# A change to a kernel

A Trainium2 kernel in Tile for eight cores. Each change is traced through the code before it is run; then its result is given, and at the end why.

## The inputs

From the reference program:

~~~python
kernel_name = 'mk_flamingo_gated_d1_seqx_r4_ca9f71'
~~~

The reference program's inputs, by name, type and shape, before any split over the cores:

~~~text
x: bfloat16 [4, 512, 256]
ctx_512: bfloat16 [4, 1601, 128]
g_xattn: bfloat16 [1]
g_ffn: bfloat16 [1]
L0_xattn_Wk: bfloat16 [256, 256]
L0_xattn_bk: bfloat16 [256]
L0_xattn_Wq: bfloat16 [256, 256]
L0_xattn_bq: bfloat16 [256]
L0_xattn_Wv: bfloat16 [256, 256]
L0_xattn_bv: bfloat16 [256]
L0_xattn_Wck: bfloat16 [128, 256]
L0_xattn_bck: bfloat16 [256]
L0_xattn_Wcq: bfloat16 [256, 256]
L0_xattn_bcq: bfloat16 [256]
L0_xattn_Wcv: bfloat16 [128, 256]
L0_xattn_bcv: bfloat16 [256]
L0_xattn_Wp: bfloat16 [256, 256]
L0_xattn_bp: bfloat16 [256]
L0_ffn_sg: bfloat16 [704, 256]
L0_ffn_su: bfloat16 [704, 256]
L0_ffn_sd: bfloat16 [256, 704]
L0_ffn_rg: bfloat16 [7, 704, 256]
L0_ffn_ru: bfloat16 [7, 704, 256]
L0_ffn_rd: bfloat16 [7, 256, 704]
L0_ffn_wr: bfloat16 [7, 256]
L0_ffn_rb: bfloat16 [7]
~~~

## The kernel

This version passes the check below.

~~~python
from concourse import mybir
import concourse.bass as bass
from concourse.masks import make_identity
from concourse.kernels.custom_comms.mesh import tile_mesh_allgather_device
BF = mybir.dt.bfloat16
F32 = mybir.dt.float32
F16 = mybir.dt.float16
U32 = mybir.dt.uint32
I32 = mybir.dt.int32
AF = mybir.ActivationFunctionType
OP = mybir.AluOpType
PSUM = bass.MemoryType.PSUM
T = 512
C = 256
CC = 128
S = 1601
NCH = 13
SP = NCH * 128
NEG = -1.0e30
S_LOW, S_HIGH = 1.0e-25, 1.0e30
I = 704
E = 7
EPS = 1e-5
WIDE = 272
MOFF = [0, 128, 256, 384, 512, 576]
def input_shard_spec():
    b = ("core_a", "core_b")
    return {"x": (b, None, None), "ctx_512": (b, None, None)}
def kernel(tc, ins, outs):
    nc = tc.nc
    v, sc, gp, te, sy = nc.vector, nc.scalar, nc.gpsimd, nc.tensor, nc.sync
    x = ins["x"][0]
    ctx = ins["ctx_512"][0]
    W = {k[9:]: a[:] for k, a in ins.items() if k.startswith("L0_xattn_")}
    Fw = {k[7:]: a[:] for k, a in ins.items() if k.startswith("L0_ffn_")}
    out = outs[0][:]
    par_v = nc.vector.partition_id() % 2
    import contextlib
    with contextlib.ExitStack() as st:
        def pool(name, bufs, space=None):
            kw = {"space": space} if space else {}
            return st.enter_context(tc.tile_pool(name=name, bufs=bufs, **kw))
        cp = pool("const", 1)
        wp = pool("work", 2)
        pp = pool("probs", 4)
        hp = pool("hid", 4)
        psS = pool("psS", 2, PSUM)
        psV = pool("psV", 1, PSUM)
        psG = pool("psG", 2, PSUM)
        psD = pool("psD", 1, PSUM)
        def ct(shape, dt, name):
            return cp.tile(shape, dt, name=name)
        flow = []
        def run(gen):
            for _ in gen:
                pass
        made = {}
        def once(shape, dt, name):
            if name not in made:
                made[name] = ct(shape, dt, name)
            return made[name]
        xp = ct([128, 2, 2, C], BF, "xp")
        sy.dma_start(out=xp[:], in_=x.rearrange("(a p two) c -> p a two c", two=2, p=128))
        ctxT = ct([128, 1, SP], BF, "ctxT")
        sy.dma_start(out=ctxT[:, :, 0:1600], in_=ctx[0:1600, :], transpose=True)
        v.memset(ctxT[:, :, 1600:SP], 0.0)
        sy.dma_start(out=ctxT[:, 0, 1600:1601], in_=ctx[1600:1601, :].rearrange("a c -> c a"))
        xa = ct([128, 4, C], BF, "xa")
        sy.dma_start(out=xa[:], in_=x.rearrange("(a p) c -> p a c", p=128))
        def load_w(eng, name, k):
            t = ct([128, k, C], BF, "w_" + name)
            eng.dma_start(out=t[:], in_=W[name].rearrange("(k p) o -> p k o", p=128))
            return t
        bcol = ct([128, 4, 2], BF, "bcol")
        def load_b(eng, i, n):
            eng.dma_start(out=bcol[:, i, :], in_=W[n].rearrange("(k p) -> p k", p=128))
        Wck = load_w(sc, "Wck", 1)
        Wcq = load_w(sc, "Wcq", 2)
        load_b(sc, 0, "bcq")
        Wcv = load_w(sc, "Wcv", 1)
        Wk = load_w(sy, "Wk", 2)
        Wv = load_w(sy, "Wv", 2)
        Wq = load_w(sy, "Wq", 2)
        Wp = load_w(sy, "Wp", 2)
        identf = ct([128, 128], F32, "identf")
        ident = ct([128, 128], F16, "ident")
        half = ct([128, 4], F32, "halfc")
        hm = ct([128, 8, 1], F16, "hm")
        hmf = ct([128, 8], F32, "hmf")
        m2 = ct([128, 2, 64], BF, "m2")
        mask = ct([128, 1, 64], BF, "mask")
        Vc = ct([128, NCH, 16, 17], F16, "Vc")
        Vs = ct([128, 4, 16, 17], F16, "Vs")
        pz = ct([128, 8, 128], BF, "pz")
        bcolf = ct([128, 4, 2], F32, "bcolf")
        xo = ct([128, 2, C], BF, "xo")
        ho = ct([128, 2, C], F16, "ho")
        hoT = ct([128, 2, 256], F16, "hoT")
        KcT = ct([128, 2, SP], F16, "KcT")
        Qc = ct([128, 2, 2, 8, 128], F16, "Qc")
        Qs = ct([128, 2, 2, 8, 128], F16, "Qs")
        gT, uT, dT = [], [], []
        for e in range(E + 1):
            g_s = Fw["sg"] if e == 0 else Fw["rg"][e - 1]
            u_s = Fw["su"] if e == 0 else Fw["ru"][e - 1]
            d_s = Fw["sd"] if e == 0 else Fw["rd"][e - 1]
            g = ct([128, 2, I], BF, f"gT{e}")
            u = ct([128, 2, I], BF, f"uT{e}")
            d = ct([128, 6, C], BF, f"dT{e}")
            sy.dma_start(out=g[:], in_=g_s, transpose=True)
            sy.dma_start(out=u[:], in_=u_s, transpose=True)
            sy.dma_start(out=d[:, 0:5, :], in_=d_s[:, 0:640], transpose=True)
            sy.dma_start(out=d[:, 5:6, :], in_=d_s[:, 576:704], transpose=True)
            gT.append(g)
            uT.append(u)
            dT.append(d)
        def rstd_of(var, n):
            r = wp.tile([128, n], F32, name="rstd")
            ve = wp.tile([128, n], F32, name="ve")
            v.tensor_scalar(ve[:], var, EPS, None, OP.add)
            gp.tensor_tensor(r[:], ve[:], half[:, 0:n], OP.pow)
            return r
        def layernorm(dst, src, n):
            mv = wp.tile([128, n, 2], F32, name=f"mv{n}")
            for i in range(n):
                bs = wp.tile([128, 6], F32, name="bs")
                v.bn_stats(bs[:], src[:, i, :])
                v.bn_aggr(mv[:, i, :], bs[:])
            r = rstd_of(mv[:, :, 1], n)
            for i in range(n):
                v.tensor_scalar(dst[:, i, :], src[:, i, :], mv[:, i, 0:1], r[:, i:i + 1],
                                OP.subtract, OP.mult)
        def mask_heads(eng, Q, g, a, qb, h0, h1):
            n = h1 - h0
            return eng.tensor_tensor(Q[:, g, a, h0:h1], qb[:, a:a + 1, :].to_broadcast([128, n, 128]),
                              hm[:, h0:h1].to_broadcast([128, n, 128]), OP.mult)
        def queries(Q, Wx, bi, g, pool=psG, tag="gu"):
            ps = pool.tile([128, 512], F32, name="psq", tag=tag)
            for k in range(2):
                te.matmul(ps[:, 0:256], lhsT=Wx[:, k, 128 * g:128 * g + 128], rhs=hoT[:, k, :],
                          start=(k == 0), stop=(k == 1))
            qb = wp.tile([128, 2, 128], F16, name="qb")
            v.tensor_scalar(qb[:, 0], ps[:, 0:128], bcolf[:, bi, g:g + 1], None, OP.add)
            mask_heads(v, Q, g, 0, qb, 0, 4)
            done = mask_heads(v, Q, g, 0, qb, 4, 8).ins
            v.tensor_scalar(qb[:, 1], ps[:, 128:256], bcolf[:, bi, g:g + 1], None, OP.add)
            mask_heads(gp, Q, g, 1, qb, 0, 8)
            return done
        def value_pair(j, eng):
            ps = psG.tile([128, 512], F32, name="psv", tag="gu")
            n = min(2, NCH - j)
            for i in range(n):
                te.matmul(ps[:, 256 * i:256 * i + 256], lhsT=ctxT[:, 0, 128 * (j + i):128 * (j + i) + 128],
                          rhs=Wcv[:, 0, :], start=True, stop=True)
            r = 65 if j == 12 else 128
            src = ps[0:r, 0:256 * n].rearrange("p (j h d) -> p (j h) d", j=n, h=16)
            dst = Vc[0:r, j:j + n, :, 0:16].rearrange("p j h d -> p (j h) d")
            if eng is sc:
                sc.copy(dst, src)
            else:
                v.tensor_copy(dst, src)
        ET = mybir.EngineType
        with tc.manual_schedule(engines={ET.DVE, ET.PE, ET.Pool, ET.Activation}):
            make_identity(nc, identf[:])
            gp.memset(hmf[:], 1.0)
            gp.affine_select(out=hmf[:], in_=hmf[:], compare_op=OP.is_ge, fill=0.0, base=0,
                             pattern=[[-16, 8]], channel_multiplier=1)
            gp.affine_select(out=hmf[:], in_=hmf[:], compare_op=OP.is_ge, fill=0.0, base=15,
                             pattern=[[16, 8]], channel_multiplier=-1)
            v.memset(half[:], -0.5)
            v.memset(m2[:], 1.0)
            gp.affine_select(out=m2[:], in_=m2[:], compare_op=OP.is_ge, fill=0.0, base=0,
                             pattern=[[1, 2], [2, 64]], channel_multiplier=-1)
            v.memset(Vc[:, 0:12, :, 16:17], 1.0)
            v.memset(Vc[:, 12, :, :], 0.0)
            v.memset(Vc[0:65, 12, :, 16:17], 1.0)
            v.memset(Vs[:, :, :, 16:17], 1.0)
            v.tensor_copy(ident[:], identf[:])
            v.tensor_copy(hm[:, :, 0], hmf[:])
            for j in range(0, SP, 1024):
                ps = psS.tile([128, 1024], F32, name="psk0", tag="s")
                n = min(1024, SP - j)
                for i in range(0, n, 512):
                    w = min(512, n - i)
                    te.matmul(ps[:, i:i + w], lhsT=Wck[:, 0, 0:128], rhs=ctxT[:, 0, j + i:j + i + w],
                              start=True, stop=True)
                sc.copy(KcT[:, 0, j:j + n], ps[:, 0:n])
            value_pair(0, sc)
            value_pair(2, sc)
            v.tensor_copy(xo[:].unsqueeze(2), xp[:, :, bass.ds(par_v, 1), :])
            layernorm(ho, xo, 2)
            pts = [psD.tile([128, 1024], F16, name="pt0", tag="d"), psV.tile([128, 1024], F16, name="pt1", tag="pv")]
            for i in range(2):
                for k in range(2):
                    te.transpose(pts[k][:, 128 * i:128 * i + 128], ho[:, i, 128 * k:128 * k + 128], ident[:])
            for k in range(2):
                v.tensor_copy(hoT[:, k, :], pts[k][:, 0:256])
            v.tensor_copy(bcolf[:, 0:1], bcol[:, 0:1])
            begun = queries(Qc, Wcq, 0, 0, psD, "d")
            value_pair(4, sc)
            v.memset(pz[:], 0.0)
        rest = tc.issue_after(begun)
        rest.__enter__()
        v.tensor_copy(mask[:], m2[:, bass.ds(par_v, 1), :])
        mk = ct([128, 2, 128], BF, "mk")
        v.memset(mk[:, 0, 64:128], 0.0)
        v.memset(mk[:, 1, 0:64], NEG)
        v.tensor_scalar(mk[:, 0, 0:64], mask[:, 0, :], 1.0, -NEG, OP.subtract, OP.mult)
        v.tensor_copy(mk[:, 1, 64:128], mk[:, 0, 0:64])
        identb = ct([128, 128], BF, "identb")
        v.tensor_copy(identb[:], identf[:])
        ones = ct([128, 128], BF, "ones")
        v.memset(ones[:], 1.0)
        iota8 = ct([128, 8], F32, "iota8")
        gp.iota(iota8[:], pattern=[[1, 8]], base=0, channel_multiplier=0,
                allow_small_or_imprecise_dtypes=True)
        def cross_keys():
            for j in range(0, SP, 512):
                n = min(512, SP - j)
                ps = psG.tile([128, 512], F32, name="psk", tag="gu")
                te.matmul(ps[:, 0:n], lhsT=Wck[:, 0, 128:256], rhs=ctxT[:, 0, j:j + n], start=True, stop=True)
                v.tensor_copy(KcT[:, 1, j:j + n], ps[:, 0:n])
                yield
        load_b(gp, 1, "bq")
        load_b(gp, 2, "bv")
        load_b(gp, 3, "bcv")
        brow = ct([128, C], BF, "brow")
        gp.dma_start(out=brow[:], in_=W["bp"].partition_broadcast(128))
        gts = ct([128, 2], BF, "gts")
        gp.dma_start(out=gts[:, 0:1], in_=ins["g_xattn"][:].partition_broadcast(128))
        gp.dma_start(out=gts[:, 1:2], in_=ins["g_ffn"][:].partition_broadcast(128))
        rbb = ct([128, E], BF, "rbb")
        gp.dma_start(out=rbb[:], in_=Fw["rb"].partition_broadcast(128))
        wr = ct([128, C], BF, "wr")
        gp.memset(wr[:], 0.0)
        gp.dma_start(out=wr[0:E, :], in_=Fw["wr"])
        KsT = ct([128, 2, 512], F16, "KsT")
        haT = ct([128, 2, 512], F16, "haT")
        tg = ct([128, 2], F32, "tg")
        tgq = ct([128, 1], F32, "tgq")
        tgh = ct([128, 1], F32, "tgh")
        xb = ct([128, 2, C], F32, "xb")
        wrT = ct([128, 2, 8], F32, "wrT")
        def self_keys(g):
            ps = psG.tile([128, 512], F32, name="psks", tag="gu")
            for k in range(2):
                te.matmul(ps[:], lhsT=Wk[:, k, 128 * g:128 * g + 128], rhs=haT[:, k, :],
                          start=(k == 0), stop=(k == 1))
            v.tensor_copy(KsT[:, g, :], ps[:])
        def setup():
            value_pair(6, v)
            yield
            ha = ct([128, 4, C], F16, "ha")
            layernorm(ha, xa, 4)
            value_pair(8, v)
            yield
            for k in range(2):
                pt = psG.tile([128, 1024], F16, name="pt", tag="gu")
                for i in range(4):
                    te.transpose(pt[:, 128 * i:128 * i + 128], ha[:, i, 128 * k:128 * k + 128], ident[:])
                v.tensor_copy(haT[:, k, :], pt[:, 0:512])
                yield
            v.tensor_copy(bcolf[:, 1:4], bcol[:, 1:4])
            queries(Qs, Wq, 1, 0)
            yield
            value_pair(10, v)
            yield
            self_keys(0)
            value_pair(12, v)
            yield
            for j in range(4):
                ps = psG.tile([128, 512], F32, name="psvs", tag="gu")
                for k in range(2):
                    te.matmul(ps[:, 0:256], lhsT=haT[:, k, 128 * j:128 * j + 128], rhs=Wv[:, k, :],
                              start=(k == 0), stop=(k == 1))
                v.tensor_copy(Vs[:, j, :, 0:16], ps[:, 0:256].rearrange("p (h d) -> p h d", h=16))
                yield
            queries(Qc, Wcq, 0, 1)
            yield
            for _ in cross_keys():
                yield
            queries(Qs, Wq, 1, 1)
            self_keys(1)
            yield
            sc.activation(tg[:], gts[:], AF.Tanh)
            v.tensor_scalar(tgq[:], tg[:, 1:2], 0.25, None, OP.mult)
            v.tensor_scalar(tgh[:], tg[:, 1:2], 0.5, None, OP.mult)
            bvs = ct([128, 2, 1], F16, "bvs")
            v.tensor_tensor(bvs[:], bcolf[:, 2, :].unsqueeze(2), bcolf[:, 3, :].unsqueeze(2), OP.add)
            bvr = ct([128, 2, 128], F16, "bvr")
            v.tensor_copy(bvr[:], bvs[:].to_broadcast([128, 2, 128]))
            psb = psD.tile([128, 512], F32, name="psb", tag="d")
            for k in range(2):
                te.matmul(psb[:, 0:256], lhsT=bvr[:, k, :], rhs=Wp[:, k, :], start=(k == 0), stop=(k == 1))
            bpf = ct([128, C], F32, "bpf")
            v.tensor_tensor(bpf[:], psb[:, 0:256], brow[:], OP.add)
            for a in range(2):
                v.scalar_tensor_tensor(xb[:, a, :], bpf[:], tg[:, 0:1], xo[:, a, :], OP.mult, OP.add)
            yield
            wrf = ct([128, C], F32, "wrf")
            v.tensor_copy(wrf[:], wr[:])
            pt = psD.tile([128, 512], F32, name="ptw", tag="d")
            for k in range(2):
                te.transpose(pt[:, 128 * k:128 * k + 128], wrf[:, 128 * k:128 * k + 128], identf[:])
            v.tensor_copy(wrT[:], pt[:, 0:256].rearrange("p (k t) -> p k t", k=2)[:, :, 0:8])
        def attention(between, finish):
            todo = []
            for a in range(2):
                for g in range(2):
                    blocks = [(0, j) for j in range(NCH)]
                    blocks[11:11] = [(1, j) for j in range(2 * a + 2)]
                    todo += [(a, g, s, j, i == 0, i == len(blocks) - 1) for i, (s, j) in enumerate(blocks)]
            fifo = []
            pvs = {}
            oks = {}
            yTs = {0: [], 1: []}
            for n in range(len(todo) + 2):
                if n < len(todo):
                    a, g, s, j, _, _ = todo[n]
                    K, Q = (KcT, Qc) if s == 0 else (KsT, Qs)
                    part = s == 1 and j == 2 * a + 1
                    diag = s == 1 and j >= 2 * a
                    ps = psS.tile([128, 1024], F32, name="pss", tag="s")
                    if part:
                        te.matmul(ps[:, 0:512], lhsT=K[:, g, 128 * j:128 * j + 128],
                                  rhs=Q[:, g, a, :, 64:128], start=True, stop=True)
                        P = pz
                        sc.activation(P[:, :, 64:128], ps[:, 0:512].rearrange("p (h q) -> p h q", h=8),
                                      AF.Exp, scale=0.25)
                        v.tensor_tensor(P[:, :, 64:128], P[:, :, 64:128], mask[:].to_broadcast([128, 8, 64]), OP.mult)
                    else:
                        for i in range(2):
                            te.matmul(ps[:, 512 * i:512 * i + 512], lhsT=K[:, g, 128 * j:128 * j + 128],
                                      rhs=Q[:, g, a, 4 * i:4 * i + 4, :], start=True, stop=True)
                        P = pp.tile([128, 8, 128], BF, name="P")
                        sc.activation(P[:], ps[:].rearrange("p (h q) -> p h q", h=8), AF.Exp, scale=0.25)
                        if diag:
                            v.tensor_tensor(P[:, :, 0:64], P[:, :, 0:64], mask[:].to_broadcast([128, 8, 64]), OP.mult)
                    fifo.append(P)
                if n >= 2:
                    a, g, s, j, first, last = todo[n - 2]
                    V = Vc if s == 0 else Vs
                    P = fifo.pop(0)
                    if first:
                        pvs[g] = psV.tile([128, 512], F32, name="pv", tag="pv")
                    pvv = pvs[g][:, 0:272].rearrange("p (s h d) -> p s h d", s=2, h=8)
                    for h in range(8):
                        te.matmul(pvv[:, s, h, :], lhsT=P[:, h, :], rhs=V[:, j, 8 * g + h, :],
                                  start=(first and h == 0), stop=(last and h == 7), skip_group_check=True)
                    if last:
                        sums = wp.tile([128, 2, 8, 1], F32, name="sums")
                        v.tensor_copy(sums[:], pvv[:, :, :, 16:17])
                        rc = wp.tile([128, 2, 8, 1], F32, name="rc")
                        v.reciprocal(rc[:], sums[:])
                        tr = normalise(a, g, pvv, rc, yTs[a])
                        next(tr)
                        if g == 0:
                            oks[a] = wp.tile([128, 2], F32, name="ok")
                        sm = wp.tile([128, 2, 8, 1], F32, name="sm")
                        v.tensor_scalar(sm[:], sums[:], S_LOW, None, OP.is_gt)
                        v.scalar_tensor_tensor(sm[:], sums[:], S_HIGH, sm[:], OP.is_lt, OP.mult)
                        v.tensor_reduce(oks[a][:, g:g + 1], sm[:].rearrange("p s h o -> p (s h o)"),
                                        mybir.AxisListType.X, OP.min)
                        flow.append(tr)
                        if g == 1:
                            flow.append(finish(a, yTs[a], oks[a]))
                if n < len(todo) + 1:
                    between(n)
        def flag_of(a, ok):
            okb = wp.tile([128, 2], BF, name="okb")
            v.tensor_copy(okb[:], ok[:])
            ps = psG.tile([128, 512], F32, name="psok", tag="gu")
            te.matmul(ps[:, 0:2], lhsT=ones[:], rhs=okb[:], start=True, stop=True)
            bad = ct([128, 2], I32, f"bad{a}")
            v.tensor_scalar(bad[:], ps[:, 0:2], 127.5, None, OP.is_lt)
            v.tensor_tensor(bad[:, 0:1], bad[:, 0:1], bad[:, 1:2], OP.max)
            return bad
        def normalise(a, g, pvv, rc, yT, pool=psD, tag="d"):
                yt = wp.tile([128, 2, 8, 16], F32, name="yt")
                v.tensor_tensor(yt[:], pvv[:, :, :, 0:16], rc[:].to_broadcast([128, 2, 8, 16]), OP.mult)
                y = wp.tile([128, 8, 16], F16, name="y")
                v.tensor_tensor(y[:], yt[:, 0], yt[:, 1], OP.add)
                yield
                pt = pool.tile([128, 1024], F16, name="pty", tag=tag)
                te.transpose(pt[:, 0:128], y[:].rearrange("p h d -> p (h d)"), ident[:])
                if len(yT) == g:
                    yT.append(ct([128, 128], F16, f"yT{a}{g}"))
                v.tensor_copy(yT[g][:], pt[:, 0:128])
        def safe_attention(a, yT):
            nself = 128 * (2 * a + 2)
            mb_ = wp.tile([128, 2, 512], F32, name="mb")
            gp.memset(mb_[:], 0.0)
            gp.affine_select(out=mb_[:], in_=mb_[:], compare_op=OP.is_ge, fill=NEG, base=256 * a,
                             pattern=[[1, 2], [-1, 512]], channel_multiplier=2)
            mq = wp.tile([128, 1, 512], F32, name="mq")
            v.tensor_copy(mq[:], mb_[:, bass.ds(par_v, 1), :])
            for g in range(2):
                mx = wp.tile([128, 2, 8, 4], F32, name="mx")
                v.memset(mx[:], 3.0 * NEG)
                for h in range(8):
                    for c, j in enumerate(range(0, 1600, 512)):
                        n = min(512, S - j)
                        ps = psG.tile([128, 512], F32, name="psm", tag="gu")
                        te.matmul(ps[:, 0:n], lhsT=Qc[:, g, a, h, :], rhs=KcT[:, g, j:j + n], start=True, stop=True)
                        v.tensor_reduce(mx[:, 0, h, c:c + 1], ps[:, 0:n], mybir.AxisListType.X, OP.max)
                    ps = psG.tile([128, 512], F32, name="psm", tag="gu")
                    te.matmul(ps[:, 0:nself], lhsT=Qs[:, g, a, h, :], rhs=KsT[:, g, 0:nself], start=True, stop=True)
                    ms = wp.tile([128, 512], F32, name="ms")
                    v.tensor_tensor(ms[:, 0:nself], ps[:, 0:nself], mq[:, 0, 0:nself], OP.add)
                    v.tensor_reduce(mx[:, 1, h, 0:1], ms[:, 0:nself], mybir.AxisListType.X, OP.max)
                m = wp.tile([128, 2, 8], F32, name="m")
                v.tensor_reduce(m[:], mx[:], mybir.AxisListType.X, OP.max)
                md = wp.tile([128, 2, 8, 128], BF, name="md")
                for s in range(2):
                    for h in range(8):
                        v.tensor_scalar(md[:, s, h, :], ident[:], m[:, s, h:h + 1], -1.0, OP.mult, OP.mult)
                pv = psD.tile([128, 512], F32, name="pvs", tag="d")
                pvv = pv[:, 0:272].rearrange("p (s h d) -> p s h d", s=2, h=8)
                blocks = [(0, j) for j in range(NCH)] + [(1, j) for j in range(2 * a + 2)]
                for bi, (s, j) in enumerate(blocks):
                    K, V, Q = (KcT, Vc, Qc) if s == 0 else (KsT, Vs, Qs)
                    diag = s == 1 and j >= 2 * a
                    ps = psS.tile([128, 1024], F32, name="pss", tag="s")
                    for i in range(2):
                        o = ps[:, 512 * i:512 * i + 512]
                        te.matmul(o, lhsT=K[:, g, 128 * j:128 * j + 128], rhs=Q[:, g, a, 4 * i:4 * i + 4, :],
                                  start=True, stop=False)
                        te.matmul(o, lhsT=ones[:], rhs=md[:, s, 4 * i:4 * i + 4, :], start=False, stop=not diag)
                        if diag:
                            d = j - 2 * a
                            te.matmul(o, lhsT=identb[:], rhs=mk[:, d:d + 1, :].to_broadcast([128, 4, 128]),
                                      start=False, stop=True)
                    P = pp.tile([128, 8, 128], BF, name="P")
                    sc.activation(P[:], ps[:].rearrange("p (h q) -> p h q", h=8), AF.Exp, scale=0.25)
                    for h in range(8):
                        te.matmul(pvv[:, s, h, :], lhsT=P[:, h, :], rhs=V[:, j, 8 * g + h, :],
                                  start=(bi == 0 and h == 0), stop=(bi == len(blocks) - 1 and h == 7),
                                  skip_group_check=True)
                rc = wp.tile([128, 2, 8, 1], F32, name="rc")
                v.reciprocal(rc[:], pvv[:, :, :, 16:17])
                run(normalise(a, g, pvv, rc, yT, psG, "gu"))
        res = [ct([128, WIDE], BF, "res0"), ct([128, C], BF, "res1")]
        def post(a, yT, st):
            ps = psD.tile([128, 512], F32, name="psp", tag="d")
            for k in range(2):
                te.matmul(ps[:, 0:256], lhsT=yT[k][:], rhs=Wp[:, k, :], start=(k == 0), stop=(k == 1))
            acc = once([128, 1, C], F32, f"acc{a}")
            v.scalar_tensor_tensor(acc[:, 0, :], ps[:, 0:256], tg[:, 0:1], xb[:, a, :], OP.mult, OP.add)
            mv = wp.tile([128, 2], F32, name="mv")
            bs = wp.tile([128, 6], F32, name="bs")
            v.bn_stats(bs[:], acc[:, 0, :])
            v.bn_aggr(mv[:], bs[:])
            r = rstd_of(mv[:, 1:2], 1)
            h2 = wp.tile([128, C], F16, name="h2")
            v.tensor_scalar(h2[:], acc[:, 0, :], mv[:, 0:1], r[:], OP.subtract, OP.mult)
            yield
            yield
            yield
            pt = psD.tile([128, 1024], F16, name="pth", tag="d")
            for k in range(2):
                te.transpose(pt[:, 128 * k:128 * k + 128], h2[:, 128 * k:128 * k + 128], ident[:])
            h2T = once([128, 2, 128], F16, f"h2T{a}")
            v.tensor_copy(h2T[:], pt[:, 0:256].rearrange("p (k t) -> p k t", k=2))
            st.update(acc=acc, h2T=h2T, mv=mv, r=r)
            yield
        def route(a, st, gate):
            acc, mv, r = st["acc"], st["mv"], st["r"]
            h2 = wp.tile([128, C], F32, name="h2f")
            v.tensor_scalar(h2[:], acc[:, 0, :], mv[:, 0:1], r[:], OP.subtract, OP.mult)
            yield
            pt = psD.tile([128, 512], F32, name="ptf", tag="d")
            for k in range(2):
                te.transpose(pt[:, 128 * k:128 * k + 128], h2[:, 128 * k:128 * k + 128], identf[:])
            h2Tf = wp.tile([128, 2, 128], F32, name="h2Tf")
            v.tensor_copy(h2Tf[:], pt[:, 0:256].rearrange("p (k t) -> p k t", k=2))
            yield
            ps = psD.tile([128, 512], F32, name="psl", tag="d")
            for k in range(2):
                te.matmul(ps[:, 0:8], lhsT=h2Tf[:, k, :], rhs=wrT[:, k, :], start=(k == 0), stop=(k == 1))
            lg = wp.tile([128, 8], F32, name="lg")
            v.memset(lg[:, 7:8], -3.0e38)
            v.tensor_tensor(lg[:, 0:E], ps[:, 0:E], rbb[:], OP.add)
            top = wp.tile([128, 8], F32, name="top")
            v.max(top[:], lg[:])
            ix = wp.tile([128, 8], U32, name="ix")
            v.max_index(ix[:], top[:], lg[:])
            ixf = wp.tile([128, 2], F32, name="ixf")
            v.tensor_copy(ixf[:], ix[:, 0:2])
            dl = wp.tile([128, 1], F32, name="dl")
            v.tensor_tensor(dl[:], top[:, 0:1], top[:, 1:2], OP.subtract)
            th = wp.tile([128, 1], F32, name="th")
            sc.activation(th[:], dl[:], AF.Tanh, scale=0.5)
            w2 = wp.tile([128, 2], F32, name="w2")
            v.tensor_scalar(w2[:, 0:1], th[:], 1.0, gate[:], OP.add, OP.mult)
            v.tensor_scalar(w2[:, 1:2], th[:], -1.0, gate[:], OP.mult, OP.mult)
            v.tensor_tensor(w2[:, 1:2], w2[:, 1:2], gate[:], OP.add)
            o1 = wp.tile([128, 8], F32, name="o1")
            v.tensor_scalar(o1[:], iota8[:], ixf[:, 0:1], w2[:, 0:1], OP.is_equal, OP.mult)
            o2 = wp.tile([128, 8], F32, name="o2")
            v.tensor_scalar(o2[:], iota8[:], ixf[:, 1:2], w2[:, 1:2], OP.is_equal, OP.mult)
            we = once([128, 8], F32, f"we{a}")
            st.update(we=we, routed=v.tensor_tensor(we[:], o1[:], o2[:], OP.add).ins)
            yield
        def ffn_early(a, acc, h2T, we, routed):
            for e in range(E + 1):
                with tc.issue_after(routed):
                    v.memset(dT[e][0:64, 5, :], 0.0)
                hb = hp.tile([128, 6, 128], BF, name="hb")
                for m in range(0, 6, 2):
                    gu = psG.tile([128, 2, 2, 128], F32, name="gu", tag="gu")
                    for q, wt in enumerate((gT[e], uT[e])):
                        for r in range(2):
                            o = MOFF[m + r]
                            for k in range(2):
                                te.matmul(gu[:, q, r, :], lhsT=wt[:, k, o:o + 128], rhs=h2T[:, k, :],
                                          start=(k == 0), stop=(k == 1))
                    t = hp.tile([128, 2, 128], BF, name="t")
                    sc.activation(t[:], gu[:, 0], AF.Tanh, scale=0.5)
                    p = hp.tile([128, 2, 128], BF, name="p")
                    v.scalar_tensor_tensor(p[:], t[:], 1.0, gu[:, 0], OP.add, OP.mult)
                    v.tensor_tensor(hb[:, m:m + 2, :], p[:], gu[:, 1], OP.mult)
                    yield
                dn = psD.tile([128, 512], F32, name="dn", tag="d")
                for m in range(6):
                    te.matmul(dn[:, 0:256], lhsT=hb[:, m, :], rhs=dT[e][:, m, :], start=(m == 0), stop=(m == 5))
                w = tgh[:] if e == 0 else we[:, e - 1:e]
                dst = res[a][:, 0:C] if e == E else acc[:, 0, :]
                v.scalar_tensor_tensor(dst, dn[:, 0:256], w, acc[:, 0, :], OP.mult, OP.add)
                yield
        def ffn_late(a, acc, h2T, we):
            def down(e, hb):
                dn = (psD if e % 2 else psV).tile([128, 512], F32, name="dnb", tag="d" if e % 2 else "pv")
                for m in range(6):
                    te.matmul(dn[:, 0:256], lhsT=hb[:, m, :], rhs=dT[e][:, m, :], start=(m == 0), stop=(m == 5))
                    if m == 2:
                        yield
                w = tg[:, 1:2] if e == 0 else we[:, e - 1:e]
                dst = res[a][:, 0:C] if e == E else acc[:, 0, :]
                v.scalar_tensor_tensor(dst, dn[:, 0:256], w, acc[:, 0, :], OP.mult, OP.add)
                yield
            prev = iter(())
            for e in range(E + 1):
                hb = hp.tile([128, 6, 128], BF, name="hb")
                for m in range(0, 6, 3):
                    gu = psS.tile([128, 2, 4, 128], F32, name="gub", tag="s")
                    for q, wt in enumerate((gT[e], uT[e])):
                        for r in range(3):
                            o = MOFF[m + r]
                            for k in range(2):
                                te.matmul(gu[:, q, r, :], lhsT=wt[:, k, o:o + 128], rhs=h2T[:, k, :],
                                          start=(k == 0), stop=(k == 1))
                    t = hp.tile([128, 3, 128], BF, name="tb")
                    sc.activation(t[:], gu[:, 0, 0:3], AF.Silu)
                    v.tensor_tensor(hb[:, m:m + 3, :], t[:], gu[:, 1, 0:3], OP.mult)
                    next(prev, None)
                prev = down(e, hb)
            for _ in prev:
                pass
        ov = out.rearrange("b (a p two) c -> a p b (two c)", two=2, p=128)
        def share(a, name):
            every = ct([128, 8, WIDE if a == 0 else C], BF, f"every{a}{name}")
            tile_mesh_allgather_device(tc, every[:], res[a][:], "R p f -> S p R f",
                                       replica_groups=[list(range(8))])
            if a == 0:
                o4 = out.rearrange("b (a p two) c -> a p b two c", two=2, p=128)[0]
                for b in range(4):
                    (sy if b % 2 else sc).dma_start(out=o4[:, b], in_=every[:, 2 * b:2 * b + 2, 0:C])
            else:
                ev = every[:].rearrange("p (b two) c -> p b (two c)", two=2)
                sy.dma_start(out=ov[a, :, 0:2], in_=ev[:, 0:2])
                sc.dma_start(out=ov[a, :, 2:4], in_=ev[:, 2:4])
            return every
        pieces = setup()
        for _ in range(4):
            next(pieces)
        rest.__exit__(None, None, None)
        state = {}
        def finish(a, yT, ok):
            st = state[a] = {"y": yT}
            if a == 0:
                run(pieces)
            for _ in post(a, yT, st):
                yield
                if a == 1:
                    next(state["early"], None)
            if a == 1:
                run(state["early"])
            st["bad"] = flag_of(a, ok)
            yield
            yield from route(a, st, tgh if a else tgq)
            if a == 0:
                v.tensor_copy(res[0][:, C:WIDE], st["bad"][:, 0:1].to_broadcast([128, WIDE - C]))
                state["early"] = ffn_early(0, st["acc"], st["h2T"], st["we"], st["routed"])
        def between(n):
            if flow:
                if next(flow[0], None) is None and not flow[0].gi_frame:
                    flow.pop(0)
            if 0 not in state:
                next(pieces, None)
                if n < 8:
                    next(pieces, None)
            elif "early" in state and n % 8:
                next(state["early"], None)
        attention(between, finish)
        for gen in flow:
            run(gen)
        badA, yA = state[0]["bad"], state[0]["y"]
        badB, yB = state[1]["bad"], state[1]["y"]
        acc, h2T, we, routed = (state[1][k] for k in ("acc", "h2T", "we", "routed"))
        bad = ct([128, 2], I32, "bad")
        v.tensor_tensor(bad[:, 0:1], badA[:, 0:1], badB[:, 0:1], OP.max)
        with tc.issue_after(routed):
            again = share(0, "first")
        anyA = ct([128, 1], F32, "anyA")
        v.tensor_reduce(anyA[:], again[:, :, C:C + 1].rearrange("p r o -> p (r o)"), mybir.AxisListType.X, OP.max)
        v.tensor_copy(bad[:, 1:2], anyA[:])
        flags = [nc.values_load(bad[0:1, i:i + 1], min_val=0, max_val=1,
                                skip_runtime_bounds_check_because="a comparison's 0 or 1") for i in range(2)]
        with tc.manual_schedule(engines={mybir.EngineType.PE}):
            ffn_late(1, acc, h2T, we)
        with tc.If(flags[0] > 0):
            for a, y in ((0, yA), (1, yB)):
                safe_attention(a, y)
                st = {}
                run(post(a, y, st))
                run(route(a, st, tgh))
                ffn_late(a, st["acc"], st["h2T"], st["we"])
        with tc.If(flags[1] > 0):
            share(0, "again")
        share(1, "first")
~~~

## The check

Each version is built for the chip and then run in the instruction-level simulator with its race detector on. The run must end, and the outputs must be finite and agree with the reference within bounds. A version can fail by a data race, a semaphore race, a deadlock, NaN or inf, wrong values, a read of memory that it has not written, or a refusal by the build. The simulator fills memory that was never written with NaN and refuses most reads of bytes that still belong to an earlier tile. Tile gives a tile its slot at its first write; tiles of one tag take their slots in the order in which the code first writes them, while other ready work may be reordered; a deadlock over slots is found when the kernel is built.

## Change 1, to the kernel above

~~~diff
--- before.py
+++ after.py
@@ -106,11 +106,16 @@
             d_s = Fw["sd"] if e == 0 else Fw["rd"][e - 1]
             g = ct([128, 2, I], BF, f"gT{e}")
             u = ct([128, 2, I], BF, f"uT{e}")
-            d = ct([128, 6, C], BF, f"dT{e}")
+            d = ct([128, 5, C], BF, f"dT{e}")
             sy.dma_start(out=g[:], in_=g_s, transpose=True)
             sy.dma_start(out=u[:], in_=u_s, transpose=True)
             sy.dma_start(out=d[:, 0:5, :], in_=d_s[:, 0:640], transpose=True)
-            sy.dma_start(out=d[:, 5:6, :], in_=d_s[:, 576:704], transpose=True)
+            if e == 0:
+                dlast = ct([128, E + 1, C], BF, "dlast")
+                sy.dma_start(out=dlast[:, 0:1, :], in_=d_s[:, 576:704], transpose=True)
+            if e == 1:
+                sy.dma_start(out=dlast[:, 1:E + 1, :].rearrange("p e c -> p (e c)").unsqueeze(1),
+                             in_=Fw["rd"].rearrange("e c i -> (e c) i")[:, 576:704], transpose=True)
             gT.append(g)
             uT.append(u)
             dT.append(d)
@@ -142,7 +147,7 @@
             qb = wp.tile([128, 2, 128], F16, name="qb")
             v.tensor_scalar(qb[:, 0], ps[:, 0:128], bcolf[:, bi, g:g + 1], None, OP.add)
             mask_heads(v, Q, g, 0, qb, 0, 4)
-            done = mask_heads(v, Q, g, 0, qb, 4, 8).ins
+            done = mask_heads(v if Q is Qc and g == 0 else gp, Q, g, 0, qb, 4, 8).ins
             v.tensor_scalar(qb[:, 1], ps[:, 128:256], bcolf[:, bi, g:g + 1], None, OP.add)
             mask_heads(gp, Q, g, 1, qb, 0, 8)
             return done
@@ -502,9 +507,9 @@
             st.update(we=we, routed=v.tensor_tensor(we[:], o1[:], o2[:], OP.add).ins)
             yield
         def ffn_early(a, acc, h2T, we, routed):
+            with tc.issue_after(routed):
+                v.memset(dlast[0:64], 0.0)
             for e in range(E + 1):
-                with tc.issue_after(routed):
-                    v.memset(dT[e][0:64, 5, :], 0.0)
                 hb = hp.tile([128, 6, 128], BF, name="hb")
                 for m in range(0, 6, 2):
                     gu = psG.tile([128, 2, 2, 128], F32, name="gu", tag="gu")
@@ -522,7 +527,7 @@
                     yield
                 dn = psD.tile([128, 512], F32, name="dn", tag="d")
                 for m in range(6):
-                    te.matmul(dn[:, 0:256], lhsT=hb[:, m, :], rhs=dT[e][:, m, :], start=(m == 0), stop=(m == 5))
+                    te.matmul(dn[:, 0:256], lhsT=hb[:, m, :], rhs=dT[e][:, m, :] if m < 5 else dlast[:, e, :], start=(m == 0), stop=(m == 5))
                 w = tgh[:] if e == 0 else we[:, e - 1:e]
                 dst = res[a][:, 0:C] if e == E else acc[:, 0, :]
                 v.scalar_tensor_tensor(dst, dn[:, 0:256], w, acc[:, 0, :], OP.mult, OP.add)
@@ -531,7 +536,7 @@
             def down(e, hb):
                 dn = (psD if e % 2 else psV).tile([128, 512], F32, name="dnb", tag="d" if e % 2 else "pv")
                 for m in range(6):
-                    te.matmul(dn[:, 0:256], lhsT=hb[:, m, :], rhs=dT[e][:, m, :], start=(m == 0), stop=(m == 5))
+                    te.matmul(dn[:, 0:256], lhsT=hb[:, m, :], rhs=dT[e][:, m, :] if m < 5 else dlast[:, e, :], start=(m == 0), stop=(m == 5))
                     if m == 2:
                         yield
                 w = tg[:, 1:2] if e == 0 else we[:, e - 1:e]
~~~

### Trace

1. The diff, hunk by hunk.
 - Loads: each `dT{e}` shrinks from [128, 6, 256] to [128, 5, 256] BF. A new const tile `dlast` [128, 8, 256] BF takes the last chunks: one transposing DMA at `e == 0` into index 0, one at `e == 1` into indices 1 to 7.
 - `queries`: heads 4 to 8 of `a = 0` move from `v` to `gp`, except for `Qc` with `g == 0`.
 - `ffn_early`: eight memsets of `dT[e][0:64, 5, :]` become one memset of `dlast[0:64]`, before the loop.
 - The down matmuls in `ffn_early` and `ffn_late` read `dlast[:, e, :]` at `m == 5`.
 No PSUM tag or explicit semaphore changes.

2. Space. Eight `dT` tiles each lose 256 × 2 = 512 bytes per partition, 4096 in all. `dlast` adds 8 × 256 × 2 = 4096. The net growth is zero.

3. Does the combined transposing DMA put the right bytes in place? `Fw["rd"]` is indexed by `e - 1` = 0 to 6, each giving [256, 704]. Merging "e c i -> (e c) i" gives [1792, 704] with an even row step of 704, because e steps 256 × 704. The column slice 576:704 gives [1792, 128].
 The destination `dlast[:, 1:8, :]` is contiguous per partition, so "p (e c)" gives [128, 1792] and `unsqueeze(1)` gives [128, 1, 1792].
 The unchanged form `d[:, 0:5, :]` from `d_s[:, 0:640]` means out[p, k, c] = in[c, 128k + p]; with k = 0 only, out[p, 0, 256(e−1) + c] = rd[e−1][c, 576 + p].
 - First, e = 1: row 0 goes to offset 0 of the slice, which is `dlast[:, 1, 0]`.
 - Middle, e = 4: row 768 goes to offset 768, which is `dlast[:, 4, 0]`.
 - Last, e = 7: rows 1536 to 1791 go to `dlast[:, 7, :]`.
 The shared expert uses `d_s = Fw["sd"]` at e = 0 and fills `dlast[:, 0]`. All eight entries are written with the mapping that the old chunk 5 had.

4. Is that DMA legal? It is issued from `sy`, into SBUF, with a 2-byte dtype. The Trainium skill's DMA page asks for HWDGE, an SBUF destination, a partition dimension that is a multiple of 16 and 32-byte alignment. 1792 = 16 × 112, the 128 columns match the 128 destination partitions, and the slice starts 512 bytes into the tile. The three-dimensional output with a middle size of 1 has the form of `ctxT[:, :, 0:1600]`, and the source row step of 704 is that of `d_s[:, 576:704]`. The longer row count of 1792 against 1600 meets no stated limit. Every printed transposing load stays on the SP stream, so no second local transposing stream arises.

5. Are the names bound? `dlast` is assigned at `e == 0` of the load loop, before `e == 1` uses it and before `ffn_early` and `ffn_late` run. Both close over the enclosing function's local. The tile is allocated once, in a pool with one buffer and its own name.

6. Does the single memset keep the right zeros? Chunk 4 covers rows 512 to 639 of I, and chunk 5, with `MOFF[5] = 576`, covers 576 to 703. The doubled rows 576 to 639 sit in partitions 0 to 63. `dlast[0:64]` names those partitions for all eight entries, 2048 elements each; partitions 64 to 127 keep rows 640 to 703. This equals the union of the eight old memsets.

7. Could a matmul read before the memset, or the memset come before the DMA? In code order the two DMAs come first, then the memset, which executes at the first `next` of `ffn_early`, then every reader of `dlast`. `run(state["early"])` in `finish(1)` exhausts that generator before `ffn_late(1, ...)` is traced, and `safe_attention` follows later still. Tile sees the memset as a write overlapping both DMA writes and each matmul as a read of the memset, so it places the waits. The `issue_after(routed)` block encloses no `yield`, and `routed` is the DVE add into `we`, on the memset's own engine.

8. Can the earlier wait block for ever? The memset now needs the combined routed load as well as the shared one. Those loads write const tiles with no earlier users and wait on no compute result. The wait can lengthen but has no path back to DVE.

9. Matmul operands at `m == 5`: `dlast[:, e, :]` is [128, 256] BF, as is `dT[e][:, m, :]` for m = 0 to 4. For e = 0, 3 and 7 the indices are within 8; m = 4 is the last of the shrunken `dT`. The start and stop flags and the `dn` slots are untouched. No remaining line reads `dT[e][:, 5]`.

10. Is the moved head mask legal on GpSimd? `Q`, `qb` and `hm` are SBUF F16; PSUM is read only by the `v.tensor_scalar` that makes `qb`. The slice is [128, 4, 128], with both inputs broadcast as in the existing `gp` call on eight heads. Partitions stay aligned, so no Q7 core reads another core's partitions.
 Neighbours on Pool: the `a = 1` mask follows, writes `Q[:, g, 1]` and reads `qb[:, 1]`, disjoint from the new write of `Q[:, g, 0, 4:8]`. DVE's next write is `qb[:, 1]`, while Pool reads `qb[:, 0]`. DVE writes heads 0 to 4 and Pool 4 to 8, without overlap. All eight heads are therefore still written before the score matmuls, and Tile adds the PE wait on Pool.

11. Slots and `begun`. `qb` has two buffers, and its release already included a Pool reader from the `a = 1` mask, so no new cycle among slots forms. The manually scheduled call is `queries(Qc, Wcq, 0, 0, psD, "d")`, for which the condition selects `v`; `begun` stays a DVE instruction and `issue_after(begun)` keeps its meaning. Other callers discard `done`.

12. Weighing. The riskiest new access is the 1792-row transposing load into `dlast[:, 1:E + 1, :]`; the contiguous merge of e and c on both sides closes its index question, and 1792 being a multiple of 16 closes the stated shape rule. The shared memset is ordered by Tile between those loads and every reader. No fault was met; the forecast is a pass, with a small remainder for a builder limit on the longer transpose.

Verdict before the run: it passes the check (chance of passing: 87 in 100).

### Result

The version passed the check.

## Why change 1 passed

A near version deadlocked:

~~~text
concourse.bass_interp.DeadlockException: Deadlock detected!
Tile dT5_196 (needed by I-199, InstDmaTransposeAnt from kernel.py::112) is waiting for a slot of tag 'dT5' (without tag= or offset=, a tile's tag is its name) of pool 'const' (bufs=1); all of that tag's slots are held by dT5_167.
If the tiles on a line above must be live at the same time, raise bufs= for their tag or give some of them another tag.
Core 0, ins I-1729, InstMatmult from kernel.py::530 deadlocked waiting for instruction I-199, InstDmaTransposeAnt from kernel.py::112 to complete in instruction I-1729
[cut]
~~~

From that version to this one:

~~~diff
--- before.py
+++ after.py
@@ -112,8 +112,8 @@
             sy.dma_start(out=d[:, 0:5, :], in_=d_s[:, 0:640], transpose=True)
             if e == 0:
-                dT5 = ct([128, E + 1, C], BF, "dT5")
-                sy.dma_start(out=dT5[:, 0:1, :], in_=d_s[:, 576:704], transpose=True)
+                dlast = ct([128, E + 1, C], BF, "dlast")
+                sy.dma_start(out=dlast[:, 0:1, :], in_=d_s[:, 576:704], transpose=True)
             if e == 1:
-                sy.dma_start(out=dT5[:, 1:E + 1, :].rearrange("p e c -> p (e c)").unsqueeze(1),
+                sy.dma_start(out=dlast[:, 1:E + 1, :].rearrange("p e c -> p (e c)").unsqueeze(1),
                              in_=Fw["rd"].rearrange("e c i -> (e c) i")[:, 576:704], transpose=True)
             gT.append(g)
@@ -509,5 +509,5 @@
         def ffn_early(a, acc, h2T, we, routed):
             with tc.issue_after(routed):
-                v.memset(dT5[0:64], 0.0)
+                v.memset(dlast[0:64], 0.0)
             for e in range(E + 1):
                 hb = hp.tile([128, 6, 128], BF, name="hb")
@@ -528,5 +528,5 @@
                 dn = psD.tile([128, 512], F32, name="dn", tag="d")
                 for m in range(6):
-                    te.matmul(dn[:, 0:256], lhsT=hb[:, m, :], rhs=dT[e][:, m, :] if m < 5 else dT5[:, e, :], start=(m == 0), stop=(m == 5))
+                    te.matmul(dn[:, 0:256], lhsT=hb[:, m, :], rhs=dT[e][:, m, :] if m < 5 else dlast[:, e, :], start=(m == 0), stop=(m == 5))
                 w = tgh[:] if e == 0 else we[:, e - 1:e]
                 dst = res[a][:, 0:C] if e == E else acc[:, 0, :]
@@ -537,5 +537,5 @@
                 dn = (psD if e % 2 else psV).tile([128, 512], F32, name="dnb", tag="d" if e % 2 else "pv")
                 for m in range(6):
-                    te.matmul(dn[:, 0:256], lhsT=hb[:, m, :], rhs=dT[e][:, m, :] if m < 5 else dT5[:, e, :], start=(m == 0), stop=(m == 5))
+                    te.matmul(dn[:, 0:256], lhsT=hb[:, m, :], rhs=dT[e][:, m, :] if m < 5 else dlast[:, e, :], start=(m == 0), stop=(m == 5))
                     if m == 2:
                         yield
~~~

The easiest place to break was the name of the new const tile. The load loop already makes `d = ct([128, 5, C], BF, f"dT{e}")`, so the names `dT0` to `dT7` are taken. `ct` passes its name to `cp`, which is `pool("const", 1)`. The message gives the rule: without `tag=` or `offset=` a tile's tag is its name, and here that tag has one slot.

The near version called the new tile `dT5`. It was made and first written at `e == 0`, and took the slot. At `e` = 5 the ordinary tile asked for the same tag: `dT5_196` waits while `dT5_167` holds the slot. The stuck load I-199 is `sy.dma_start(out=d[:, 0:5, :], ...)`, and I-1729 is a down matmul in `ffn_early` that waits for it, likely the one reading `dT[5]`. The holder cannot be released before its own readers, among them `dT5[:, e, :]` for later experts and again in `ffn_late`, and those stand behind the blocked matmul. So the wait closes on itself.

`dlast = ct([128, E + 1, C], BF, "dlast")` matches no other printed const name, so both tiles have a slot. The four hunks only rename the tile.

The trace in hindsight. The forecast was right. Step 5 decided it: "The tile is allocated once, in a pool with one buffer and its own name" is the fact that separates this version from the deadlocked one. It stated that without listing the `dT{e}` names, and the closing step put the main risk in the 1792-row transpose instead. The pass settles that doubt for the builder and the simulator: the long transposing load is accepted, and the outputs agree within bounds. It also fits steps 7, 8, 10 and 11 on the order of the memset, the longer wait and the moved head mask. A chip run is not run.

To carry over. When a change adds a named tile to a one-buffer pool in which a loop also makes formatted names, expand that format over every trip and compare, since tiles of the same name in that pool without `tag=` or `offset=` share the slot.
